# A change to a kernel

A Trainium2 kernel in raw Bass. Each change is traced through the code before it is run; then its result is given, and at the end why.

## The kernel

This version passes the check below. Parts that the changes do not touch are left out, as marked.

~~~python
from contextlib import ExitStack
import concourse.bass as bass
from concourse import mybir
F32 = mybir.dt.float32
F32R = mybir.dt.float32r
I32 = mybir.dt.int32
ALU = mybir.AluOpType
ACT = mybir.ActivationFunctionType
P = 128
LOOKED_UP = (6, 9, 15, 16, 17, 18, 20, 22, 25)
GATHERED = tuple(f for f in range(26) if f not in LOOKED_UP)
FEATURES = 1 + len(GATHERED) + len(LOOKED_UP)
ROWS = 1 + len(GATHERED)
LOOKUPS = len(LOOKED_UP)
PAIRS = FEATURES * (FEATURES - 1) // 2
LATER = FEATURES - 1
BANK = 512
TILES = 4
CHUNK = TILES * P
GROUP = 4
GROUPS = P // GROUP
TALL = GROUP * FEATURES
QUAD = 32
ACROSS = (GROUP - 1) * QUAD + QUAD - 4
TURN = BANK // P
TURNS = -(-ROWS // TURN)
UNIT = 8
UNITS = GROUPS // UNIT
COLS_TURNS = -(-LATER // TURN)
K_PAIRS = 3
PK = PAIRS // K_PAIRS
K1 = 1 + K_PAIRS
K_ROWS = 8
HOTS = LOOKUPS * K_ROWS
H1_SLOTS = 2
HOT_SLOTS = 4
ID_SLOTS = 2
RING_ROWS = 44
RING_TILES = 3
BLOCKS = {
    **{("unit", t, u): 4 for t in range(1, TILES) for u in range(UNITS)},
# ... lines 42 to 44 left out
FIRST_HOTS = ("unit", 0, 2)
LATE = 6
assert sum(BLOCKS.values()) == HOTS and sum(n for step, n in BLOCKS.items() if step[0] == "unit") == LATE * K_ROWS
STEPS = ([("unit", t, u) for t in range(TILES) for u in range(UNITS)] + [("columns", g) for g in range(COLS_TURNS)]
         + [("pairs", k) for k in range(K_PAIRS)] + [("layer1", n) for n in range(4)])
LAYER2_AFTER = ((), (0,), (), (1, 2))
DMA = 16
SPREAD = 112
def offset(row):
    return row * FEATURES - row * (row + 1) // 2
def turn_range(g):
    return g * TURN, min((g + 1) * TURN, ROWS)
def turns_before(u, awaited):
    if awaited and u >= UNITS - 1:
        return range(TURNS - 1, TURNS - 1 + (u == UNITS))
    return range(-(-u * TURNS // UNITS), min(-(-(u + 1) * TURNS // UNITS), TURNS))
def turns_until(row):
    return row // ROWS * TURNS + row % ROWS // TURN + 1
def blocks_before(step):
    return sum(BLOCKS.get(before, 0) for before in STEPS[:STEPS.index(step)])
def blocks_after(*step):
    return range(blocks_before(step), blocks_before(step) + BLOCKS.get(step, 0))
def hots_after(*step):
    ahead = [min(n + HOT_SLOTS, HOTS) for n in (blocks_before(step), blocks_before(step) + BLOCKS.get(step, 0))]
    if STEPS.index(step) <= STEPS.index(FIRST_HOTS):
        return range(ahead[1] if step == FIRST_HOTS else 0)
    return range(ahead[0], ahead[1])
def dlrm_tower(nc, dense, ids, ids_t, tables, w1, b1, w2, b2, w3, out):
    B, D = dense.shape
    H1, H2 = w1.shape[1], w2.shape[1]
    N1, N2 = H1 // P, H2 // P
    chunks = B // CHUNK
    RK = tables[LOOKED_UP[0]].shape[0] // K_ROWS
    assert D == P and PK * K_PAIRS == PAIRS and B % CHUNK == 0
    assert all(tables[f].shape[0] == RK * K_ROWS for f in LOOKED_UP) and K_ROWS % HOT_SLOTS == 0
    first_pair, dense_again = D, D + PAIRS
    ALL_TURNS, ALL_UNITS = TILES * TURNS, TILES * UNITS
    COLS_STEPS = (-(-COLS_TURNS // 2), COLS_TURNS // 2)
    with ExitStack() as ctx:
        def sb(name, shape, dt=F32):
            return ctx.enter_context(nc.sbuf_tensor(name, shape, dt))
        def sem(name):
            return ctx.enter_context(nc.semaphore(name))
        ident = sb("ident", [P, P])
        w1_hi = sb("w1_hi", [P, K1, H1], F32R)
        w1_lo = sb("w1_lo", [P, K1, H1], F32R)
        w2_hi = sb("w2_hi", [P, N1, H2], F32R)
        w2_lo = sb("w2_lo", [P, N1, H2], F32R)
# ... lines 93 to 95 left out
        table_hi = sb("table_hi", [RK, LOOKUPS, K_ROWS, D], F32R)
        table_lo = sb("table_lo", [RK, LOOKUPS, K_ROWS, D], F32R)
        row_number_int = sb("row_number_int", [RK, K_ROWS], I32)
        index = sb("index", [P, chunks * TILES, 26], I32)
        rows = sb("rows", [P, RING_ROWS, D])
        turned = sb("turned", [P, 2, GROUPS, TALL])
        table_ids = sb("table_ids", [P, ID_SLOTS, CHUNK], I32)
        one_hot = sb("one_hot", [RK, HOT_SLOTS, CHUNK], F32R)
        looked_up = sb("looked_up", [P, LOOKUPS, CHUNK])
        input_hi = sb("input_hi", [P, K1, CHUNK], F32R)
        input_lo = sb("input_lo", [P, K1, CHUNK], F32R)
        gram = sb("gram", [P, TILES * GROUPS, LATER])
        h1_hi = sb("h1_hi", [P, H1_SLOTS, CHUNK], F32R)
        h1_lo = sb("h1_lo", [P, H1_SLOTS, CHUNK], F32R)
        pairs = turned[:, (TILES - 1) % 2].rearrange("p i f -> p (i f)")[:, 0:GROUP * PAIRS].rearrange("p (q f) -> p q f", q=GROUP)
        late_room = gram[:].rearrange("p a f -> p (a f)")
        h2 = late_room[:, 0:N2 * CHUNK].rearrange("p (n b) -> p n b", n=N2)
        y = late_room[0:1, N2 * CHUNK:(N2 + 1) * CHUNK]
        y_unit = N2 * CHUNK // (UNIT * LATER)
        raw = [room[0:RK, n * K_ROWS * D:(n + 1) * K_ROWS * D]
               for room in (looked_up[:, 0:LOOKUPS - 2].rearrange("p s b -> p (s b)"), turned[:].rearrange("p a i f -> p (a i f)"))
               for n in range(room.shape[1] // (K_ROWS * D))][0:LOOKUPS]
        w1_raw = gram[:].rearrange("p a f -> p (a f)")[:, 0:(K1 + 1) * H1].rearrange("p (k n) -> p k n", k=K1 + 1)
        w2_raw = looked_up[:, LOOKUPS - 2:LOOKUPS].rearrange("p s b -> p (s b)")
        assert N1 * H2 == 2 * CHUNK
        turn_bank = [ctx.enter_context(nc.psum_tensor(f"turn_bank{i}", [P, TURN, P], F32)) for i in range(2)]
        gram_bank = [ctx.enter_context(nc.psum_tensor(f"gram_bank{i}", [P, BANK], F32)) for i in range(2)]
        spare_bank = ctx.enter_context(nc.psum_tensor("spare_bank", [P, BANK], F32))
        row_number = ctx.enter_context(nc.psum_tensor("row_number", [P, BANK], F32))
        late_bank = [ctx.enter_context(nc.psum_tensor(f"late_bank{i}", [P, BANK], F32)) for i in range(2)]
        ident_made = sem("ident_made")
        numbers_made = sem("numbers_made")
        numbers_ready = sem("numbers_ready")
        weights_loaded = sem("weights_loaded")
# ... lines 130 to 133 left out
        w1_merged = sem("w1_merged")
        w1_hi_made = sem("w1_hi_made")
        w1_lo_made = sem("w1_lo_made")
        w2_hi_made = sem("w2_hi_made")
        w2_lo_made = sem("w2_lo_made")
        index_loaded = [sem(f"index_loaded{i}") for i in range(2)]
        dense_loaded = [sem(f"dense_loaded{i}") for i in range(RING_TILES)]
        ids_loaded = [sem(f"ids_loaded{s}") for s in range(LOOKUPS)]
        gathered = [[sem(f"gathered{i}_{g}") for g in range(TURNS)] for i in range(RING_TILES)]
        one_hot_made = sem("one_hot_made")
        one_hot_used = sem("one_hot_used")
        found_copied = sem("found_copied")
        found_placed = sem("found_placed")
        rows_turned = sem("rows_turned")
        rows_copied = sem("rows_copied")
        gram_done = sem("gram_done")
        gaps_cleared = sem("gaps_cleared")
        gram_copied = [sem(f"gram_copied{i}") for i in range(2)]
        cols_turned = sem("cols_turned")
        cols_copied = [sem(f"cols_copied{i}") for i in range(2)]
# ... lines 154 to 157 left out
        dense_split = sem("dense_split")
# ... lines 159 to 169 left out
        weight_loads = [
            (w1_raw[:, 0, :], w1[0:D, :]),
            (w1_raw[0:PK, 1:K1, :], w1_rows),
            (w1_raw[:, K1, :], w1[dense_again:dense_again + D, :]),
            (w2_raw.rearrange("p (k n) -> p k n", k=N1), w2.rearrange("(k p) n -> p k n", p=P)),
            (w3_sb[:], w3),
            (b1_sb[:], b1),
            (b2_sb[:], b2),
        ]
        index_tiles = ids.rearrange("(n p) f -> p n f", p=P)
        dense_tiles = dense.rearrange("(n p) d -> n p d", p=P)
        free_bank = [bank[:] for bank in (*gram_bank, spare_bank)]
# ... lines 182 to 188 left out
        def copy_products(engine, c, n):
            mine = int(engine is nc.scalar)
            copy = nc.scalar.copy if mine else nc.vector.tensor_copy
            if n // 2 == y_unit // 2:
                engine.wait_ge(stored, (c + 1) * DMA)
            engine.wait_ge(gram_done, c * ALL_UNITS + n + 1)
            of = gram_bank[mine][0:ACROSS, 0:UNIT * LATER].rearrange("p (k f) -> p k f", k=UNIT)
            copy(gram[0:ACROSS, n * UNIT:(n + 1) * UNIT, :], of).then_inc(gram_copied[mine], 1)
        def copy_cols(engine, c, g):
            copy = nc.scalar.copy if g % 2 else nc.vector.tensor_copy
            if g < 2:
                engine.wait_ge(dense_split, (c + 2) * TILES)
            engine.wait_ge(cols_turned, c * COLS_TURNS + g + 1)
            for i in range(g * TURN, min((g + 1) * TURN, LATER)):
                of = cols_bank[g][:, i % TURN * P:(i % TURN + 1) * P].rearrange("p (q f) -> p q f", q=GROUP)
                last = copy(pairs[:, :, offset(i):offset(i + 1)], of[:, :, i + 1:FEATURES])
            last.then_inc(cols_copied[g % 2], 1)
        def found_bank(s):
            return late_bank[s % 2][:] if s < LATE else whole_turn_bank[(s + 1) % 2]
        def height(k):
            return P if k == 0 else PK
        block = ctx.enter_context(nc.Block())
        @block.sync
        def _(sp):
            def load_dense(c, t):
                n = c * TILES + t
                if n * ROWS >= RING_ROWS:
                    sp.wait_ge(rows_turned, turns_until(n * ROWS - RING_ROWS))
                sp.dma_start(rows[:, n * ROWS % RING_ROWS, :], dense_tiles[n]).then_inc(dense_loaded[n % RING_TILES], DMA)
            def load_ids(c, s):
                lookup = c * LOOKUPS + s
                if lookup >= ID_SLOTS:
                    sp.wait_ge(one_hot_made, (lookup - ID_SLOTS + 1) * K_ROWS)
                sp.dma_start(table_ids[:, lookup % ID_SLOTS, :],
                             ids_t[LOOKED_UP[s], c * CHUNK:(c + 1) * CHUNK].partition_broadcast(P)).then_inc(ids_loaded[s], DMA)
            def load_table(s):
                of = tables[LOOKED_UP[s]].rearrange("(p k) d -> p (k d)", k=K_ROWS)
                sp.dma_start(raw[s][0:SPREAD], of[0:SPREAD]).then_inc(table_loaded[s], DMA)
                sp.dma_start(raw[s][SPREAD:RK], of[SPREAD:RK]).then_inc(table_rest_loaded[s], DMA)
            def store(c):
                sp.wait_ge(y_copied, c + 2)
                sp.dma_start(out[c * CHUNK:(c + 1) * CHUNK, :].rearrange("b n -> n b"), y).then_inc(stored, DMA)
            sp.dma_start(index[:, 0:1, :], index_tiles[:, 0:1, :]).then_inc(index_loaded[0], DMA)
            load_ids(0, 0)
            load_table(0)
            load_dense(0, 0)
            sp.dma_start(index[:, 1:, :], index_tiles[:, 1:, :]).then_inc(index_loaded[1], DMA)
            load_table(1)
            load_ids(0, 1)
            for s in range(2, LOOKUPS):
                load_table(s)
            load_dense(0, 1)
            load_ids(0, ID_SLOTS)
            for to, of in weight_loads:
                sp.dma_start(to, of).then_inc(weights_loaded, DMA)
            load_dense(0, 2)
            for s in range(ID_SLOTS + 1, LOOKUPS):
                load_ids(0, s)
            load_dense(0, 3)
            for c in range(1, chunks):
                for s in range(ID_SLOTS):
# ... lines 250 to 257 left out
            store(chunks - 1)
            sp.wait_ge(stored, (chunks + 1) * DMA)
        @block.gpsimd
        def _(pool):
            pool.memset(ident[:], 0.0).then_inc(ident_made, 1)
            pool.iota(row_number_int[:], pattern=[[1, K_ROWS]], base=0, channel_multiplier=K_ROWS).then_inc(numbers_made, 1)
            pool.wait_ge(ident_made, 1)
            pool.affine_select(out=ident[:], in_=ident[:], compare_op=ALU.not_equal, fill=1.0, base=0,
                               pattern=[[-1, P]], channel_multiplier=1).then_inc(ident_made, 1)
            for t in range(chunks * TILES):
                if t < 2:
                    pool.wait_ge(index_loaded[t], DMA)
                for n, f in enumerate(GATHERED):
                    row = t * ROWS + n + 1
                    if row >= RING_ROWS and (n == 0 or (row - RING_ROWS) % ROWS % TURN == 0):
                        pool.wait_ge(rows_turned, turns_until(row - RING_ROWS))
                    pool.indirect_dma_start(
                        out=rows[:, row % RING_ROWS, :], out_offset=None, in_=tables[f],
                        in_offset=bass.IndirectOffsetOnAxis(ap=index[:, t, f:f + 1], axis=0),
                    ).then_inc(gathered[t % RING_TILES][(n + 1) // TURN], DMA)
        @block.tensor
        def _(pe):
            def look_up(c, blocks):
                for n in blocks:
                    s, k = divmod(n, K_ROWS)
                    if k == 0 and s >= LATE:
                        pe.wait_ge(rows_copied, (c + 1) * ALL_TURNS)
                    if k == 0 and s >= 2:
                        pe.wait_ge(found_copied, (c + 1) * LOOKUPS + s - 1)
                    pe.wait_ge(one_hot_made, c * HOTS + n + 1)
                    hot = one_hot[:, n % HOT_SLOTS, :]
                    bank = found_bank(s)
                    pe.matmul(bank, table_hi[:, s, k, :], hot, start=k == 0, stop=False)
                    pe.matmul(bank, table_lo[:, s, k, :], hot, start=False, stop=k == K_ROWS - 1).then_inc(one_hot_used, 1)
            def turn_rows(c, t, turns):
                tile = c * TILES + t
                i, times = tile % RING_TILES, tile // RING_TILES + 1
                for g in turns:
                    n = t * TURNS + g
                    f0, f1 = turn_range(g)
                    if g == 0:
                        pe.wait_ge(dense_loaded[i], times * DMA)
                        pe.wait_ge(found_copied, (c + 2) * LOOKUPS)
                    pe.wait_ge(gathered[i][g], times * DMA * (f1 - f0 - (g == 0)))
                    pe.wait_ge(rows_copied, (c + 1) * ALL_TURNS + n - 1)
                    for f in range(f0, f1):
                        last = pe.transpose(turn_bank[n % 2][:, f - f0, :], rows[:, (tile * ROWS + f) % RING_ROWS, :], ident[:])
                    last.then_inc(rows_turned, 1)
            def products(c, t, u):
                if u == 0:
                    pe.wait_ge(rows_copied, (c + 1) * ALL_TURNS + (t + 1) * TURNS)
                    pe.wait_ge(found_placed, (c + 1) * TILES + t + 1)
                n = t * UNITS + u
                pe.wait_ge(gram_copied[n % 2], (c + 1) * (ALL_UNITS // 2) + n // 2)
                for k in range(UNIT):
                    for q in range(GROUP):
                        sample = turned[:, t % 2, u * UNIT + k, q * FEATURES:(q + 1) * FEATURES]
                        last = pe.matmul(gram_bank[n % 2][q * QUAD:q * QUAD + FEATURES, k * LATER:(k + 1) * LATER],
                                         sample, sample[:, 0:LATER], start=True, stop=True)
                last.then_inc(gram_done, 1)
            def turn_products(c, g):
                if g == 0:
# ... lines 320 to 366 left out
            def layer3(c):
                for k in range(N2):
                    pe.wait_ge(h2_made, (c + 1) * N2 + k + 1)
                    last = pe.matmul(y_bank, w3_sb[:, k:k + 1], h2[:, k, :], start=k == 0, stop=k == N2 - 1)
                last.then_inc(y_summed, 1)
            def work_off(c, more):
                for t in range(TILES):
                    awaited = not more and t == TILES - 2
                    for u in range(UNITS):
                        if t + 1 < TILES:
                            turn_rows(c, t + 1, turns_before(u, awaited))
                        products(c, t, u)
                        if more:
                            if blocks_before(("unit", t, u)) == 0:
                                pe.wait_ge(y_copied, c + 1)
                            look_up(c + 1, blocks_after("unit", t, u))
                    if awaited:
                        turn_rows(c, t + 1, turns_before(UNITS, awaited))
                dense_ahead(c, 0, more)
                for g in range(COLS_TURNS):
                    turn_products(c, g)
                    if more:
                        if g == COLS_TURNS - 1:
                            pe.wait_ge(cols_copied[1], c * COLS_STEPS[1] + 1)
                        look_up(c + 1, blocks_after("columns", g))
                for k in range(K_PAIRS):
                    turn_pairs(c, k)
                    if more:
                        look_up(c + 1, blocks_after("pairs", k))
                dense_ahead(c, 1, more)
                for n in range(N1):
                    layer1(c, n)
                    if more:
                        look_up(c + 1, blocks_after("layer1", n))
                    for k in LAYER2_AFTER[n]:
                        layer2(c, k)
                if more:
                    turn_rows(c + 1, 0, range(0, 2))
                layer2(c, N1 - 1)
                if more:
                    turn_rows(c + 1, 0, range(2, TURNS))
                layer3(c)
            for s in range(LOOKUPS):
                pe.wait_ge(lo_made, s + 1)
                look_up(0, range(s * K_ROWS, (s + 1) * K_ROWS))
            pe.wait_ge(ident_made, 2)
            pe.wait_ge(gaps_cleared, 2)
            turn_rows(0, 0, range(TURNS))
            pe.wait_ge(weights_loaded, len(weight_loads) * DMA)
            pe.wait_ge(w1_lo_made, K1)
            pe.wait_ge(w2_lo_made, 1)
            for c in range(chunks - 1):
                work_off(c, True)
            work_off(chunks - 1, False)
        @block.scalar
        def _(act):
            def copy_found(c, blocks):
                for n in blocks:
                    s = n // K_ROWS
                    if n == K_ROWS - 1:
                        act.wait_ge(found_placed, (c + 1) * TILES)
                    if n % K_ROWS == K_ROWS - 1:
                        act.wait_ge(one_hot_used, (c + 1) * HOTS + n + 1)
                        bank = found_bank(s)
                        nc.scalar.copy(looked_up[:, s, :], bank).then_inc(found_copied, 1)
            def place_found(c, t):
                act.wait_ge(found_copied, (c + 2) * LOOKUPS)
                if t >= 2:
                    act.wait_ge(gram_done, c * ALL_UNITS + (t - 1) * UNITS)
                to = turned[:, t % 2].rearrange("p i (q f) -> p f q i", q=GROUP)[:, ROWS:FEATURES]
                of = looked_up[:, :, t * P:(t + 1) * P].rearrange("p s (q i) -> p s q i", q=GROUP)
                nc.scalar.copy(to, of).then_inc(found_placed, 1)
            def copy_rows(c, t, turns):
                for g in turns:
                    n = t * TURNS + g
                    if g == 0:
                        act.wait_ge(dense_split, (c + 1) * TILES + t - 1)
                    act.wait_ge(rows_turned, c * ALL_TURNS + n + 1)
                    f0, f1 = turn_range(g)
                    to = turned[:, t % 2].rearrange("p i (q f) -> p f q i", q=GROUP)
                    of = turn_bank[n % 2][:, 0:f1 - f0, :].rearrange("p f (q i) -> p f q i", q=GROUP)
                    nc.scalar.copy(to[:, f0:f1], of).then_inc(rows_copied, 1)
            def copy_pairs(c, k):
                act.wait_ge(pairs_turned, c * K_PAIRS + k + 1)
                nc.scalar.copy(input_hi[0:PK, 1 + k, :], pairs_bank[k][0:PK, :]).then_inc(pairs_hi_made, 1)
            def relu1(c, n):
                if n >= H1_SLOTS:
                    act.wait_ge(h1_used, c * (N1 - 1) + n - H1_SLOTS + 1)
                act.wait_ge(h1_summed, c * N1 + n + 1)
                for to, made in ((h1_hi[:, n % H1_SLOTS, :], h1_hi_made), (h1_bank[n], h1_made)):
                    nc.scalar.activation(to, h1_bank[n], ACT.Relu, bias=b1_sb[:, n:n + 1]).then_inc(made, 1)
            def relu2(c, n):
                act.wait_ge(h2_summed, c * N2 + n + 1)
                nc.scalar.activation(h2[:, n, :], h2_bank[n], ACT.Relu,
                                     bias=b2_sb[:, n:n + 1]).then_inc(h2_made, 1)
            def copy_output(c):
                act.wait_ge(y_summed, c + 1)
                nc.scalar.copy(y, y_bank).then_inc(y_copied, 1)
            def work_off(c, more):
                for t in range(TILES):
                    awaited = not more and t == TILES - 2
                    for u in range(UNITS):
                        if u == 0 and t == TILES - 2:
                            place_found(c, TILES - 1)
                            if more:
                                copy_found(c + 1, range(blocks_before(("unit", t, 0))))
                        if t + 1 < TILES:
                            copy_rows(c, t + 1, turns_before(u, awaited))
                        if u % 2:
                            copy_products(act, c, t * UNITS + u)
                        if u == 1 and t < TILES - 2:
                            place_found(c, t + 1)
                        if more and t >= TILES - 2:
                            copy_found(c + 1, blocks_after("unit", t, u))
                    if awaited:
                        copy_rows(c, t + 1, turns_before(UNITS, awaited))
                for g in range(COLS_TURNS):
                    if g % 2:
                        copy_cols(act, c, g)
                    if more:
                        copy_found(c + 1, blocks_after("columns", g))
                for k in range(K_PAIRS):
                    copy_pairs(c, k)
                    if more:
                        copy_found(c + 1, blocks_after("pairs", k))
                for n in range(N1):
                    relu1(c, n)
                    if more:
                        copy_found(c + 1, blocks_after("layer1", n))
                if more:
                    copy_rows(c + 1, 0, range(0, 2))
                    place_found(c + 1, 0)
                for n in range(N2):
                    relu2(c, n)
                if more:
                    copy_rows(c + 1, 0, range(2, TURNS))
                copy_output(c)
            act.sem_inc(rows_copied, ALL_TURNS)
            act.sem_inc(found_copied, LOOKUPS)
            act.sem_inc(found_placed, TILES)
            act.sem_inc(gram_copied[1], ALL_UNITS // 2)
            act.sem_inc(h2_made, N2)
            act.sem_inc(y_copied, 1)
            act.sem_inc(stored, DMA)
            for s in range(LOOKUPS):
                act.wait_ge(table_loaded[s], DMA)
                act.wait_ge(table_rest_loaded[s], DMA)
                nc.scalar.copy(table_hi[:, s].rearrange("p k d -> p (k d)"), raw[s]).then_inc(hi_made, 1)
            for s in range(LOOKUPS):
                if s == LOOKUPS - 2:
                    act.wait_ge(w2_lo_made, 1)
                copy_found(0, range(s * K_ROWS, (s + 1) * K_ROWS))
                if s == LOOKUPS - 3:
                    act.wait_ge(w1_merged, 1)
                    nc.scalar.copy(w2_hi[:].rearrange("p k n -> p (k n)"), w2_raw).then_inc(w2_hi_made, 1)
                    for k in range(K1):
                        nc.scalar.copy(w1_hi[0:height(k), k], w1_raw[0:height(k), k]).then_inc(w1_hi_made, 1)
            act.wait_ge(lo_made, LOOKUPS)
            act.wait_ge(w1_lo_made, K1)
            copy_rows(0, 0, range(TURNS))
            place_found(0, 0)
            for c in range(chunks - 1):
                work_off(c, True)
            work_off(chunks - 1, False)
        @block.vector
        def _(dve):
            def one_hots(c, blocks):
                for n in blocks:
                    s, k = divmod(n, K_ROWS)
                    if k == 0:
                        dve.wait_ge(ids_loaded[s], (c + 1) * DMA)
                    dve.wait_ge(one_hot_used, (c + 1) * HOTS + n - HOT_SLOTS + 1)
                    nc.vector.tensor_tensor(one_hot[:, n % HOT_SLOTS, :], table_ids[0:RK, (c * LOOKUPS + s) % ID_SLOTS, :],
                                            row_number[0:RK, k:k + 1].broadcast_to([RK, CHUNK]), ALU.is_equal).then_inc(one_hot_made, 1)
            def copy(to, of):
                return nc.vector.tensor_tensor(to, of, of, ALU.max)
            def split_dense(c, t):
                samples = slice(t * P, (t + 1) * P)
                dense_t = turned[:, t % 2].rearrange("p i (q f) -> p f q i", q=GROUP)[:, 0]
                hi, lo = (part[:, 0, samples].rearrange("p (q i) -> p q i", q=GROUP) for part in (input_hi, input_lo))
                copy(hi, dense_t).then_inc(dense_hi_made, 1)
                dve.wait_ge(dense_hi_made, c * TILES + t + 1)
                nc.vector.tensor_tensor(lo, dense_t, hi.bitcast(F32), ALU.subtract).then_inc(dense_split, 1)
            def split_pairs(c, k):
                dve.wait_ge(pairs_hi_made, c * K_PAIRS + k + 1)
                nc.vector.tensor_tensor(input_lo[0:PK, 1 + k, :], pairs_bank[k][0:PK, :],
                                        input_hi[0:PK, 1 + k, :].bitcast(F32), ALU.subtract).then_inc(pairs_split, 1)
            def split_h1(c, n):
                dve.wait_ge(h1_hi_made, c * N1 + n + 1)
                dve.wait_ge(h1_made, c * N1 + n + 1)
                nc.vector.tensor_tensor(h1_lo[:, n % H1_SLOTS, :], h1_bank[n],
                                        h1_hi[:, n % H1_SLOTS, :].bitcast(F32), ALU.subtract).then_inc(h1_split, 1)
            def work_off(c, more):
                for t in range(TILES):
                    for u in range(UNITS):
                        if u % 2 == 0:
                            copy_products(dve, c, t * UNITS + u)
                        if u + 1 == UNITS:
                            split_dense(c, t)
                        if more:
                            one_hots(c + 1, hots_after("unit", t, u))
                for g in range(COLS_TURNS):
                    if g % 2 == 0:
                        copy_cols(dve, c, g)
                    if more:
                        one_hots(c + 1, hots_after("columns", g))
                for k in range(K_PAIRS):
                    split_pairs(c, k)
                    if more:
                        one_hots(c + 1, hots_after("pairs", k))
                for n in range(N1):
                    if more:
                        one_hots(c + 1, hots_after("layer1", n))
                    split_h1(c, n)
            dve.sem_inc(gram_copied[0], ALL_UNITS // 2)
            dve.sem_inc(one_hot_used, HOTS)
            dve.sem_inc(dense_split, TILES)
            dve.wait_ge(numbers_made, 1)
            nc.vector.tensor_copy(row_number[0:RK, 0:K_ROWS], row_number_int[:]).then_inc(numbers_ready, 1)
            for i in range(2):
                nc.vector.memset(gram_bank[i][:, 0:UNIT * LATER], 0.0).then_inc(gaps_cleared, 1)
            dve.wait_ge(numbers_ready, 1)
            one_hots(0, range(HOT_SLOTS))
            for s in range(LOOKUPS):
                dve.wait_ge(hi_made, s + 1)
                nc.vector.tensor_tensor(table_lo[:, s].rearrange("p k d -> p (k d)"), raw[s],
                                        table_hi[:, s].rearrange("p k d -> p (k d)").bitcast(F32), ALU.subtract).then_inc(lo_made, 1)
                one_hots(0, range(max(HOT_SLOTS, s * K_ROWS), (s + 1) * K_ROWS))
                if s == LOOKUPS - 3:
                    dve.wait_ge(weights_loaded, len(weight_loads) * DMA)
                    nc.vector.tensor_tensor(w1_raw[:, 0], w1_raw[:, 0], w1_raw[:, K1], ALU.add).then_inc(w1_merged, 1)
                if s == LOOKUPS - 1:
                    dve.wait_ge(w2_hi_made, 1)
                    nc.vector.tensor_tensor(w2_lo[:].rearrange("p k n -> p (k n)"), w2_raw,
                                            w2_hi[:].rearrange("p k n -> p (k n)").bitcast(F32), ALU.subtract).then_inc(w2_lo_made, 1)
                    for k in range(K1):
                        dve.wait_ge(w1_hi_made, k + 1)
                        nc.vector.tensor_tensor(w1_lo[0:height(k), k], w1_raw[0:height(k), k],
                                                w1_hi[0:height(k), k].bitcast(F32), ALU.subtract).then_inc(w1_lo_made, 1)
            dve.wait_ge(w1_lo_made, K1)
            dve.wait_ge(lo_made, LOOKUPS)
            for c in range(chunks - 1):
                work_off(c, True)
            work_off(chunks - 1, False)
_TABLES = [f"tbl_{i}" for i in range(26)]
_INS = ["r_dense_features", "ids", *_TABLES, "W_top1", "b_top1", "W_top2", "b_top2", "W_top3"]
_BY_PARTITION = ("b_top1", "b_top2", "W_top3")
# ... lines 614 to 621 left out
def kernel(**inputs):
# ... lines 623 to 633 left out
    for name, a in given.items():
        a = _np.ascontiguousarray(a)
        arrays[f"in_{name}_dram"] = a
        args[name] = nc.dram_tensor(f"in_{name}_dram", a.shape, _mybir.dt.from_np(a.dtype), kind="ExternalInput").ap()
    shape = (given["r_dense_features"].shape[0], 1)
    out = nc.dram_tensor("out_0_dram", shape, F32, kind="ExternalOutput").ap()
# ... lines 640 to 644 left out
~~~

## The check

Each version is built for the chip and then run in the instruction-level simulator with its race detector on. The run must end, and the outputs must be finite and agree with the reference within bounds. A version can fail by a data race, a semaphore race, a deadlock, NaN or inf, wrong values, a read of memory that it has not written, or a refusal by the build. The simulator fills memory that was never written with NaN and refuses most reads of bytes that still belong to an earlier tile.

## Change 1, to the kernel above

~~~diff
--- before.py
+++ after.py
@@ -35,6 +35,8 @@
 H1_SLOTS = 2
 HOT_SLOTS = 4
 ID_SLOTS = 2
+ID_BANKS = 3
+FIRST_TILES = (0, 1, TILES)
 RING_ROWS = 44
 RING_TILES = 3
 BLOCKS = {
@@ -96,6 +98,7 @@
         table_hi = sb("table_hi", [RK, LOOKUPS, K_ROWS, D], F32R)
         table_lo = sb("table_lo", [RK, LOOKUPS, K_ROWS, D], F32R)
         row_number_int = sb("row_number_int", [RK, K_ROWS], I32)
+        row_number_sb = sb("row_number_sb", [RK, K_ROWS])
         index = sb("index", [P, chunks * TILES, 26], I32)
         rows = sb("rows", [P, RING_ROWS, D])
         turned = sb("turned", [P, 2, GROUPS, TALL])
@@ -108,16 +111,18 @@
         h1_hi = sb("h1_hi", [P, H1_SLOTS, CHUNK], F32R)
         h1_lo = sb("h1_lo", [P, H1_SLOTS, CHUNK], F32R)
         pairs = turned[:, (TILES - 1) % 2].rearrange("p i f -> p (i f)")[:, 0:GROUP * PAIRS].rearrange("p (q f) -> p q f", q=GROUP)
+        raw = [room[0:RK, n * K_ROWS * D:(n + 1) * K_ROWS * D]
+               for room in (looked_up[:, 0:LOOKUPS - 2].rearrange("p s b -> p (s b)"), turned[:].rearrange("p a i f -> p (a i f)"))
+               for n in range(room.shape[1] // (K_ROWS * D))][0:LOOKUPS]
         late_room = gram[:].rearrange("p a f -> p (a f)")
         h2 = late_room[:, 0:N2 * CHUNK].rearrange("p (n b) -> p n b", n=N2)
         y = late_room[0:1, N2 * CHUNK:(N2 + 1) * CHUNK]
         y_unit = N2 * CHUNK // (UNIT * LATER)
-        raw = [room[0:RK, n * K_ROWS * D:(n + 1) * K_ROWS * D]
-               for room in (looked_up[:, 0:LOOKUPS - 2].rearrange("p s b -> p (s b)"), turned[:].rearrange("p a i f -> p (a i f)"))
-               for n in range(room.shape[1] // (K_ROWS * D))][0:LOOKUPS]
-        w1_raw = gram[:].rearrange("p a f -> p (a f)")[:, 0:(K1 + 1) * H1].rearrange("p (k n) -> p k n", k=K1 + 1)
-        w2_raw = looked_up[:, LOOKUPS - 2:LOOKUPS].rearrange("p s b -> p (s b)")
-        assert N1 * H2 == 2 * CHUNK
+        w1_raw = late_room[:, 0:K1 * H1].rearrange("p (k n) -> p k n", k=K1)
+        w2_raw = late_room[:, K1 * H1:K1 * H1 + N1 * H2]
+        w1_again = looked_up[:, LOOKUPS - 3, :]
+        id_rows = table_ids[0:26, 0, :]
+        id_values = table_ids[0:26, 1, :].bitcast(F32)
         turn_bank = [ctx.enter_context(nc.psum_tensor(f"turn_bank{i}", [P, TURN, P], F32)) for i in range(2)]
         gram_bank = [ctx.enter_context(nc.psum_tensor(f"gram_bank{i}", [P, BANK], F32)) for i in range(2)]
         spare_bank = ctx.enter_context(nc.psum_tensor("spare_bank", [P, BANK], F32))
@@ -136,18 +141,22 @@
         w1_lo_made = sem("w1_lo_made")
         w2_hi_made = sem("w2_hi_made")
         w2_lo_made = sem("w2_lo_made")
-        index_loaded = [sem(f"index_loaded{i}") for i in range(2)]
+        index_loaded = [sem(f"index_loaded{i}") for i in range(len(FIRST_TILES))]
+        id_rows_loaded = sem("id_rows_loaded")
+        id_values_made = sem("id_values_made")
+        ids_spread = sem("ids_spread")
+        ids_copied = sem("ids_copied")
         dense_loaded = [sem(f"dense_loaded{i}") for i in range(RING_TILES)]
         ids_loaded = [sem(f"ids_loaded{s}") for s in range(LOOKUPS)]
         gathered = [[sem(f"gathered{i}_{g}") for g in range(TURNS)] for i in range(RING_TILES)]
         one_hot_made = sem("one_hot_made")
         one_hot_used = sem("one_hot_used")
         found_copied = sem("found_copied")
+        first_placed = sem("first_placed")
         found_placed = sem("found_placed")
         rows_turned = sem("rows_turned")
-        rows_copied = sem("rows_copied")
+        rows_copied = [sem(f"rows_copied{i}") for i in range(2)]
         gram_done = sem("gram_done")
-        gaps_cleared = sem("gaps_cleared")
         gram_copied = [sem(f"gram_copied{i}") for i in range(2)]
         cols_turned = sem("cols_turned")
         cols_copied = [sem(f"cols_copied{i}") for i in range(2)]
@@ -170,7 +179,7 @@
         weight_loads = [
             (w1_raw[:, 0, :], w1[0:D, :]),
             (w1_raw[0:PK, 1:K1, :], w1_rows),
-            (w1_raw[:, K1, :], w1[dense_again:dense_again + D, :]),
+            (w1_again, w1[dense_again:dense_again + D, :]),
             (w2_raw.rearrange("p (k n) -> p k n", k=N1), w2.rearrange("(k p) n -> p k n", p=P)),
             (w3_sb[:], w3),
             (b1_sb[:], b1),
@@ -203,6 +212,32 @@
                 of = cols_bank[g][:, i % TURN * P:(i % TURN + 1) * P].rearrange("p (q f) -> p q f", q=GROUP)
                 last = copy(pairs[:, :, offset(i):offset(i + 1)], of[:, :, i + 1:FEATURES])
             last.then_inc(cols_copied[g % 2], 1)
+        def copy_rows(engine, c, t, turns):
+            copy = nc.scalar.copy if engine is nc.scalar else nc.vector.tensor_copy
+            for g in turns:
+                n = t * TURNS + g
+                engine.wait_ge(dense_split, (c + 1) * TILES + t - 1)
+                engine.wait_ge(rows_turned, c * ALL_TURNS + n + 1)
+                f0, f1 = turn_range(g)
+                to = turned[:, t % 2].rearrange("p i (q f) -> p f q i", q=GROUP)
+                of = turn_bank[n % 2][:, 0:f1 - f0, :].rearrange("p f (q i) -> p f q i", q=GROUP)
+                copy(to[:, f0:f1], of).then_inc(rows_copied[n % 2], 1)
+        def place_found(engine, c, t):
+            copy, placed = (nc.scalar.copy, found_placed) if engine is nc.scalar else (nc.vector.tensor_copy, first_placed)
+            engine.wait_ge(found_copied, (c + 2) * LOOKUPS)
+            if t >= 2:
+                engine.wait_ge(gram_done, c * ALL_UNITS + (t - 1) * UNITS)
+            to = turned[:, t % 2].rearrange("p i (q f) -> p f q i", q=GROUP)[:, ROWS:FEATURES]
+            of = looked_up[:, :, t * P:(t + 1) * P].rearrange("p s (q i) -> p s q i", q=GROUP)
+            copy(to, of).then_inc(placed, 1)
+        def wait_all_rows(engine, turns):
+            for i in range(2):
+                if (turns + 1 - i) // 2 > 0:
+                    engine.wait_ge(rows_copied[i], (turns + 1 - i) // 2)
+        def id_bank(s):
+            return free_bank[s % ID_BANKS][0:RK, :]
+        def id_slot(s):
+            return looked_up[0:RK, LOOKUPS - 2 + (s + 1) % 2, :]
         def found_bank(s):
             return late_bank[s % 2][:] if s < LATE else whole_turn_bank[(s + 1) % 2]
         def height(k):
@@ -217,8 +252,7 @@
                 sp.dma_start(rows[:, n * ROWS % RING_ROWS, :], dense_tiles[n]).then_inc(dense_loaded[n % RING_TILES], DMA)
             def load_ids(c, s):
                 lookup = c * LOOKUPS + s
-                if lookup >= ID_SLOTS:
-                    sp.wait_ge(one_hot_made, (lookup - ID_SLOTS + 1) * K_ROWS)
+                sp.wait_ge(one_hot_made, max(lookup - ID_SLOTS + 1, LOOKUPS) * K_ROWS)
                 sp.dma_start(table_ids[:, lookup % ID_SLOTS, :],
                              ids_t[LOOKED_UP[s], c * CHUNK:(c + 1) * CHUNK].partition_broadcast(P)).then_inc(ids_loaded[s], DMA)
             def load_table(s):
@@ -228,22 +262,22 @@
             def store(c):
                 sp.wait_ge(y_copied, c + 2)
                 sp.dma_start(out[c * CHUNK:(c + 1) * CHUNK, :].rearrange("b n -> n b"), y).then_inc(stored, DMA)
-            sp.dma_start(index[:, 0:1, :], index_tiles[:, 0:1, :]).then_inc(index_loaded[0], DMA)
-            load_ids(0, 0)
+            def load_index(i):
+                first, end = [*FIRST_TILES, chunks * TILES][i:i + 2]
+                sp.dma_start(index[:, first:end, :], index_tiles[:, first:end, :]).then_inc(index_loaded[i], DMA)
+            load_index(0)
+            sp.dma_start(id_rows, ids_t[:, 0:CHUNK]).then_inc(id_rows_loaded, DMA)
             load_table(0)
             load_dense(0, 0)
-            sp.dma_start(index[:, 1:, :], index_tiles[:, 1:, :]).then_inc(index_loaded[1], DMA)
-            load_table(1)
-            load_ids(0, 1)
-            for s in range(2, LOOKUPS):
+            load_index(1)
+            for s in range(1, LOOKUPS):
                 load_table(s)
-            load_dense(0, 1)
-            load_ids(0, ID_SLOTS)
+                if s == 4:
+                    load_dense(0, 1)
             for to, of in weight_loads:
                 sp.dma_start(to, of).then_inc(weights_loaded, DMA)
+            load_index(2)
             load_dense(0, 2)
-            for s in range(ID_SLOTS + 1, LOOKUPS):
-                load_ids(0, s)
             load_dense(0, 3)
             for c in range(1, chunks):
                 for s in range(ID_SLOTS):
@@ -265,8 +299,8 @@
             pool.affine_select(out=ident[:], in_=ident[:], compare_op=ALU.not_equal, fill=1.0, base=0,
                                pattern=[[-1, P]], channel_multiplier=1).then_inc(ident_made, 1)
             for t in range(chunks * TILES):
-                if t < 2:
-                    pool.wait_ge(index_loaded[t], DMA)
+                if t in FIRST_TILES:
+                    pool.wait_ge(index_loaded[FIRST_TILES.index(t)], DMA)
                 for n, f in enumerate(GATHERED):
                     row = t * ROWS + n + 1
                     if row >= RING_ROWS and (n == 0 or (row - RING_ROWS) % ROWS % TURN == 0):
@@ -281,7 +315,7 @@
                 for n in blocks:
                     s, k = divmod(n, K_ROWS)
                     if k == 0 and s >= LATE:
-                        pe.wait_ge(rows_copied, (c + 1) * ALL_TURNS)
+                        wait_all_rows(pe, c * ALL_TURNS)
                     if k == 0 and s >= 2:
                         pe.wait_ge(found_copied, (c + 1) * LOOKUPS + s - 1)
                     pe.wait_ge(one_hot_made, c * HOTS + n + 1)
@@ -299,14 +333,18 @@
                         pe.wait_ge(dense_loaded[i], times * DMA)
                         pe.wait_ge(found_copied, (c + 2) * LOOKUPS)
                     pe.wait_ge(gathered[i][g], times * DMA * (f1 - f0 - (g == 0)))
-                    pe.wait_ge(rows_copied, (c + 1) * ALL_TURNS + n - 1)
+                    if c * ALL_TURNS + n >= 2:
+                        pe.wait_ge(rows_copied[n % 2], (c * ALL_TURNS + n) // 2)
                     for f in range(f0, f1):
                         last = pe.transpose(turn_bank[n % 2][:, f - f0, :], rows[:, (tile * ROWS + f) % RING_ROWS, :], ident[:])
                     last.then_inc(rows_turned, 1)
             def products(c, t, u):
                 if u == 0:
-                    pe.wait_ge(rows_copied, (c + 1) * ALL_TURNS + (t + 1) * TURNS)
-                    pe.wait_ge(found_placed, (c + 1) * TILES + t + 1)
+                    wait_all_rows(pe, c * ALL_TURNS + (t + 1) * TURNS)
+                    if t == 0:
+                        pe.wait_ge(first_placed, c + 1)
+                    else:
+                        pe.wait_ge(found_placed, c * (TILES - 1) + t)
                 n = t * UNITS + u
                 pe.wait_ge(gram_copied[n % 2], (c + 1) * (ALL_UNITS // 2) + n // 2)
                 for k in range(UNIT):
@@ -406,11 +444,23 @@
                 if more:
                     turn_rows(c + 1, 0, range(2, TURNS))
                 layer3(c)
+            def spread_ids(s):
+                if s == 0:
+                    pe.wait_ge(ident_made, 2)
+                    pe.wait_ge(id_values_made, 1)
+                if s >= ID_BANKS:
+                    pe.wait_ge(ids_copied, s - ID_BANKS + 1)
+                f = LOOKED_UP[s]
+                pe.matmul(id_bank(s), ident[0:26, f:f + 1].broadcast_to([26, RK]), id_values,
+                          start=True, stop=True).then_inc(ids_spread, 1)
+            for s in range(ID_BANKS):
+                spread_ids(s)
             for s in range(LOOKUPS):
                 pe.wait_ge(lo_made, s + 1)
                 look_up(0, range(s * K_ROWS, (s + 1) * K_ROWS))
-            pe.wait_ge(ident_made, 2)
-            pe.wait_ge(gaps_cleared, 2)
+                if s + ID_BANKS < LOOKUPS:
+                    spread_ids(s + ID_BANKS)
+            pe.wait_ge(ids_copied, LOOKUPS)
             turn_rows(0, 0, range(TURNS))
             pe.wait_ge(weights_loaded, len(weight_loads) * DMA)
             pe.wait_ge(w1_lo_made, K1)
@@ -423,29 +473,13 @@
             def copy_found(c, blocks):
                 for n in blocks:
                     s = n // K_ROWS
-                    if n == K_ROWS - 1:
-                        act.wait_ge(found_placed, (c + 1) * TILES)
+                    if n == K_ROWS - 1 and c > 0:
+                        act.wait_ge(first_placed, c)
+                        act.wait_ge(found_placed, c * (TILES - 1))
                     if n % K_ROWS == K_ROWS - 1:
                         act.wait_ge(one_hot_used, (c + 1) * HOTS + n + 1)
                         bank = found_bank(s)
                         nc.scalar.copy(looked_up[:, s, :], bank).then_inc(found_copied, 1)
-            def place_found(c, t):
-                act.wait_ge(found_copied, (c + 2) * LOOKUPS)
-                if t >= 2:
-                    act.wait_ge(gram_done, c * ALL_UNITS + (t - 1) * UNITS)
-                to = turned[:, t % 2].rearrange("p i (q f) -> p f q i", q=GROUP)[:, ROWS:FEATURES]
-                of = looked_up[:, :, t * P:(t + 1) * P].rearrange("p s (q i) -> p s q i", q=GROUP)
-                nc.scalar.copy(to, of).then_inc(found_placed, 1)
-            def copy_rows(c, t, turns):
-                for g in turns:
-                    n = t * TURNS + g
-                    if g == 0:
-                        act.wait_ge(dense_split, (c + 1) * TILES + t - 1)
-                    act.wait_ge(rows_turned, c * ALL_TURNS + n + 1)
-                    f0, f1 = turn_range(g)
-                    to = turned[:, t % 2].rearrange("p i (q f) -> p f q i", q=GROUP)
-                    of = turn_bank[n % 2][:, 0:f1 - f0, :].rearrange("p f (q i) -> p f q i", q=GROUP)
-                    nc.scalar.copy(to[:, f0:f1], of).then_inc(rows_copied, 1)
             def copy_pairs(c, k):
                 act.wait_ge(pairs_turned, c * K_PAIRS + k + 1)
                 nc.scalar.copy(input_hi[0:PK, 1 + k, :], pairs_bank[k][0:PK, :]).then_inc(pairs_hi_made, 1)
@@ -467,19 +501,19 @@
                     awaited = not more and t == TILES - 2
                     for u in range(UNITS):
                         if u == 0 and t == TILES - 2:
-                            place_found(c, TILES - 1)
+                            place_found(act, c, TILES - 1)
                             if more:
                                 copy_found(c + 1, range(blocks_before(("unit", t, 0))))
                         if t + 1 < TILES:
-                            copy_rows(c, t + 1, turns_before(u, awaited))
+                            copy_rows(act, c, t + 1, turns_before(u, awaited))
                         if u % 2:
                             copy_products(act, c, t * UNITS + u)
                         if u == 1 and t < TILES - 2:
-                            place_found(c, t + 1)
+                            place_found(act, c, t + 1)
                         if more and t >= TILES - 2:
                             copy_found(c + 1, blocks_after("unit", t, u))
                     if awaited:
-                        copy_rows(c, t + 1, turns_before(UNITS, awaited))
+                        copy_rows(act, c, t + 1, turns_before(UNITS, awaited))
                 for g in range(COLS_TURNS):
                     if g % 2:
                         copy_cols(act, c, g)
@@ -494,37 +528,47 @@
                     if more:
                         copy_found(c + 1, blocks_after("layer1", n))
                 if more:
-                    copy_rows(c + 1, 0, range(0, 2))
-                    place_found(c + 1, 0)
+                    copy_rows(act, c + 1, 0, (0,))
                 for n in range(N2):
                     relu2(c, n)
                 if more:
-                    copy_rows(c + 1, 0, range(2, TURNS))
+                    copy_rows(act, c + 1, 0, (2, 4))
                 copy_output(c)
-            act.sem_inc(rows_copied, ALL_TURNS)
             act.sem_inc(found_copied, LOOKUPS)
-            act.sem_inc(found_placed, TILES)
             act.sem_inc(gram_copied[1], ALL_UNITS // 2)
             act.sem_inc(h2_made, N2)
             act.sem_inc(y_copied, 1)
             act.sem_inc(stored, DMA)
-            for s in range(LOOKUPS):
+            def round_table(s):
                 act.wait_ge(table_loaded[s], DMA)
                 act.wait_ge(table_rest_loaded[s], DMA)
                 nc.scalar.copy(table_hi[:, s].rearrange("p k d -> p (k d)"), raw[s]).then_inc(hi_made, 1)
-            for s in range(LOOKUPS):
-                if s == LOOKUPS - 2:
-                    act.wait_ge(w2_lo_made, 1)
-                copy_found(0, range(s * K_ROWS, (s + 1) * K_ROWS))
-                if s == LOOKUPS - 3:
+            def copy_ids(s):
+                if s >= 2:
+                    act.wait_ge(one_hot_made, (s - 1) * K_ROWS)
+                act.wait_ge(ids_spread, s + 1)
+                nc.scalar.copy(id_slot(s), id_bank(s)).then_inc(ids_copied, 1)
+            round_table(0)
+            copy_ids(0)
+            round_table(1)
+            copy_ids(1)
+            round_table(2)
+            round_table(3)
+            for s in range(2, LOOKUPS):
+                copy_ids(s)
+                if s - 2 == LOOKUPS - 3:
                     act.wait_ge(w1_merged, 1)
-                    nc.scalar.copy(w2_hi[:].rearrange("p k n -> p (k n)"), w2_raw).then_inc(w2_hi_made, 1)
-                    for k in range(K1):
-                        nc.scalar.copy(w1_hi[0:height(k), k], w1_raw[0:height(k), k]).then_inc(w1_hi_made, 1)
+                copy_found(0, range((s - 2) * K_ROWS, (s - 1) * K_ROWS))
+                if s + 2 < LOOKUPS:
+                    round_table(s + 2)
+            nc.scalar.copy(w2_hi[:].rearrange("p k n -> p (k n)"), w2_raw).then_inc(w2_hi_made, 1)
+            for k in range(K1):
+                nc.scalar.copy(w1_hi[0:height(k), k], w1_raw[0:height(k), k]).then_inc(w1_hi_made, 1)
+            copy_found(0, range((LOOKUPS - 2) * K_ROWS, HOTS))
             act.wait_ge(lo_made, LOOKUPS)
+            copy_rows(act, 0, 0, (0, 2, 4))
+            act.wait_ge(w2_lo_made, 1)
             act.wait_ge(w1_lo_made, K1)
-            copy_rows(0, 0, range(TURNS))
-            place_found(0, 0)
             for c in range(chunks - 1):
                 work_off(c, True)
             work_off(chunks - 1, False)
@@ -534,10 +578,18 @@
                 for n in blocks:
                     s, k = divmod(n, K_ROWS)
                     if k == 0:
-                        dve.wait_ge(ids_loaded[s], (c + 1) * DMA)
+                        if c == 0:
+                            dve.wait_ge(ids_copied, s + 1)
+                        else:
+                            dve.wait_ge(ids_loaded[s], c * DMA)
                     dve.wait_ge(one_hot_used, (c + 1) * HOTS + n - HOT_SLOTS + 1)
-                    nc.vector.tensor_tensor(one_hot[:, n % HOT_SLOTS, :], table_ids[0:RK, (c * LOOKUPS + s) % ID_SLOTS, :],
-                                            row_number[0:RK, k:k + 1].broadcast_to([RK, CHUNK]), ALU.is_equal).then_inc(one_hot_made, 1)
+                    hot = one_hot[:, n % HOT_SLOTS, :]
+                    if c == 0:
+                        last = nc.vector.tensor_scalar(hot, id_slot(s), row_number_sb[:, k:k + 1], None, ALU.is_equal)
+                    else:
+                        last = nc.vector.tensor_tensor(hot, table_ids[0:RK, (c * LOOKUPS + s) % ID_SLOTS, :],
+                                                       row_number[0:RK, k:k + 1].broadcast_to([RK, CHUNK]), ALU.is_equal)
+                    last.then_inc(one_hot_made, 1)
             def copy(to, of):
                 return nc.vector.tensor_tensor(to, of, of, ALU.max)
             def split_dense(c, t):
@@ -578,33 +630,38 @@
                     if more:
                         one_hots(c + 1, hots_after("layer1", n))
                     split_h1(c, n)
+                if more:
+                    place_found(dve, c + 1, 0)
+                    copy_rows(dve, c + 1, 0, (1, 3))
             dve.sem_inc(gram_copied[0], ALL_UNITS // 2)
             dve.sem_inc(one_hot_used, HOTS)
             dve.sem_inc(dense_split, TILES)
+            dve.wait_ge(id_rows_loaded, DMA)
+            nc.vector.tensor_copy(id_values, id_rows).then_inc(id_values_made, 1)
             dve.wait_ge(numbers_made, 1)
             nc.vector.tensor_copy(row_number[0:RK, 0:K_ROWS], row_number_int[:]).then_inc(numbers_ready, 1)
-            for i in range(2):
-                nc.vector.memset(gram_bank[i][:, 0:UNIT * LATER], 0.0).then_inc(gaps_cleared, 1)
-            dve.wait_ge(numbers_ready, 1)
+            nc.vector.tensor_copy(row_number_sb[:], row_number_int[:]).then_inc(numbers_ready, 1)
+            dve.wait_ge(numbers_ready, 2)
             one_hots(0, range(HOT_SLOTS))
             for s in range(LOOKUPS):
                 dve.wait_ge(hi_made, s + 1)
                 nc.vector.tensor_tensor(table_lo[:, s].rearrange("p k d -> p (k d)"), raw[s],
                                         table_hi[:, s].rearrange("p k d -> p (k d)").bitcast(F32), ALU.subtract).then_inc(lo_made, 1)
                 one_hots(0, range(max(HOT_SLOTS, s * K_ROWS), (s + 1) * K_ROWS))
-                if s == LOOKUPS - 3:
+                if s == LOOKUPS - 2:
                     dve.wait_ge(weights_loaded, len(weight_loads) * DMA)
-                    nc.vector.tensor_tensor(w1_raw[:, 0], w1_raw[:, 0], w1_raw[:, K1], ALU.add).then_inc(w1_merged, 1)
-                if s == LOOKUPS - 1:
-                    dve.wait_ge(w2_hi_made, 1)
-                    nc.vector.tensor_tensor(w2_lo[:].rearrange("p k n -> p (k n)"), w2_raw,
-                                            w2_hi[:].rearrange("p k n -> p (k n)").bitcast(F32), ALU.subtract).then_inc(w2_lo_made, 1)
-                    for k in range(K1):
-                        dve.wait_ge(w1_hi_made, k + 1)
-                        nc.vector.tensor_tensor(w1_lo[0:height(k), k], w1_raw[0:height(k), k],
-                                                w1_hi[0:height(k), k].bitcast(F32), ALU.subtract).then_inc(w1_lo_made, 1)
+                    nc.vector.tensor_tensor(w1_raw[:, 0], w1_raw[:, 0], w1_again, ALU.add).then_inc(w1_merged, 1)
+            dve.wait_ge(w2_hi_made, 1)
+            nc.vector.tensor_tensor(w2_lo[:].rearrange("p k n -> p (k n)"), w2_raw,
+                                    w2_hi[:].rearrange("p k n -> p (k n)").bitcast(F32), ALU.subtract).then_inc(w2_lo_made, 1)
+            for k in range(K1):
+                dve.wait_ge(w1_hi_made, k + 1)
+                nc.vector.tensor_tensor(w1_lo[0:height(k), k], w1_raw[0:height(k), k],
+                                        w1_hi[0:height(k), k].bitcast(F32), ALU.subtract).then_inc(w1_lo_made, 1)
             dve.wait_ge(w1_lo_made, K1)
             dve.wait_ge(lo_made, LOOKUPS)
+            place_found(dve, 0, 0)
+            copy_rows(dve, 0, 0, (1, 3))
             for c in range(chunks - 1):
                 work_off(c, True)
             work_off(chunks - 1, False)
~~~

### Trace

1. Hunks in order.
- Constants `ID_BANKS`, `FIRST_TILES`, and SBUF `row_number_sb`.
- `w1_raw`/`w2_raw` move into `late_room`; `w1_again` is `looked_up` slot 6; `id_rows`/`id_values` view `table_ids`.
- Semaphores: third `index_loaded`, `id_rows_loaded`, `id_values_made`, `ids_spread`, `ids_copied`, `first_placed`; `rows_copied` becomes a pair; `gaps_cleared` goes.
- `copy_rows`/`place_found` take an engine; `wait_all_rows`, `id_bank`, `id_slot` appear.
- SP: chunk 0's ids come as one 26-row load; the load order changes.
- Pool: waits at tiles 0, 1, 4.
- PE: new `rows_copied` waits, `spread_ids`.
- ACT: a rearranged prologue.
- DVE: `tensor_scalar` one-hots in chunk 0, no memset, and tile 0's placement and odd turns.

2. Shapes. FEATURES = 27, ROWS = 18, TURNS = 5, UNITS = 4, LATER = 26, PAIRS = 351, PK = 117, K1 = 4. `LAYER2_AFTER` gives N1 = 4, so H1 = 512; the old assert gives H2 = 256. `late_room` has 128*26 = 3328 columns; `w1_raw` takes 0..2047 and `w2_raw` 2048..3071, which fits. Raw tables 0..2 occupy `looked_up` slots 0..5 and tables 3..8 occupy `turned`. Slot 6 is `w1_again`, and slots 7, 8 are id slots, so the initial loads do not overlap.

3. SBUF growth is 32 B per partition. The large tensors sum to about 217,600 B, plus `chunks*416` for the index; `chunks` is not printed. The passing version already fits within the 229,376 B of a partition, and 32 B is lost only if it sat at the edge.

4. Id spreading. `id_rows` holds 26 int32 rows in slot 0; DVE converts them to float32 in slot 1 after `id_rows_loaded`. PE waits `ident_made` 2 and `id_values_made` 1. Column f of the identity, broadcast over RK columns, selects id row f onto every output partition. Both operands are float32 with K = 26 from partition 0, and 512 output columns are one bank: legal. Values are 1.0 times an integer plus zeros, so they stay exact.

5. Bank reuse. `spread_ids(3)` writes gram_bank0 after `ids_copied` 1; s = 8 writes the spare bank after `ids_copied` 6. Chunk 0 lookups use the late banks for s < 6 and turn banks afterwards, so no overlap. `pe.wait_ge(ids_copied, LOOKUPS)` precedes all products.

6. Does the prologue lock? ACT: tables 0, 1 with ids 0, 1, then tables 2, 3. `copy_ids(2)` needs `one_hot_made` 8 and `ids_spread` 3. DVE makes hots 0..3 after `ids_copied` 1, table_lo 0, then hots 4..7 as PE uses hots 0..3; PE needs only `lo_made` 1. That moves. Middle, s = 4: `one_hot_made` 24 needs table 2, ids 2 and `found_copied` 9+1, all given earlier; `ids_spread` 5 follows `look_up` 1. Last, s = 8: `one_hot_made` 56 needs PE in lookup 6, which waits `found_copied` 14, and copies 0..5 bring it to 15. Then ACT waits `w1_merged`; DVE must finish hots 56..63, PE's lookup 7 waits `found_copied` 15, present. `copy_found(6)` makes it 16, releasing lookup 8. DVE then meets `w2_hi_made`, which ACT gives without needing DVE. No cycle.

7. Does a found copy overwrite live ids or weights? Slot 7 is written after `one_hot_used` 72+64, hence after lookup 7's one-hots read it. Slot 8 waits 72+72. Slot 6 waits `w1_merged`. Slot 8's ids 2 replace ids 0 after `one_hot_made` 8. Slots 0..5 are protected by lookups waiting for `lo_made`.

8. Later ids. `load_ids(1, 0)` waits max(8, 9)*8 = 72, after every chunk-0 hot and therefore every spread of `id_values`. Lookup 11 waits 80, which frees lookup 9's slot. `ids_loaded[s]` at chunk c is awaited at c*16, matching the absent chunk-0 load. The caller in the omitted SP lines is not visible.

9. The removed memset covered gap partitions: `copy_products` reads `gram_bank[..][0:124, 0:208]`, while products write only 27 rows per quadrant. Who writes rows 27..31 now? The id matmuls write `[0:RK, :]` of both gram banks, all 512 columns. This needs RK >= 124. RK is not printed; `SPREAD = 112` with a remainder and K_ROWS = 8 suits RK = 125 (1000 rows), but this is inference. The gap values are finite ids; the start=True products touch data only at their own outputs. `copy_cols` reads only `i + 1:FEATURES`, so gap columns are discarded.

10. `rows_copied`. Twenty turns per chunk keep parity. Turn n = 5 of chunk 0 waits `rows_copied[1]` >= 2, which is turns 1 and 3; n = 6 waits `[0]` >= 3. Chunk 1's first odd turn, global 21, waits 10. For 5 turns `wait_all_rows` asks 3 and 2. DVE and ACT both increment `[1]`; can ACT's count stand in for DVE's? ACT copies turn 5 only after `rows_turned`, which PE raises after seeing 2. The next chunk's DVE copies follow `[1]` >= 10 likewise. Each threshold therefore has one ordered set of increments.

11. Placement counts. ACT places tiles 1..3, so `c*3 + t` is right; DVE places tile 0, so `first_placed` is c+1. `copy_found(c)` waits c and 3c, protecting `looked_up` from both readers.

12. DVE at a chunk's end writes `turned[:, 0]`. Its chunk-c readers are tile 2's products, finished before tile 3's `gram_done` that DVE awaited, and `split_dense(c, 2)`, covered by `dense_split` in `copy_cols`. `pairs` lies in half 1. In the prologue DVE holds `lo_made` 9, and lo follows hi. ACT writes features of even turns beside DVE's odd ones: disjoint elements, and distinct PSUM banks (0 and 1).

13. Chunk turnover. PE turns 0, 1, runs layer2, then turns 2..4. ACT copies turn 0, runs relu2, then 2 and 4; DVE copies 1 and 3 after `split_h1(3)`. Turn 3 waits DVE's copy of 1, turn 4 ACT's copy of 2; layer3 and `copy_output` come after. All proceed. `place_found` waits for founds whose last hots precede `split_h1(3)`.

14. Gram aliasing. ACT waits `w2_lo_made` and `w1_lo_made`; DVE's first gram write waits `gram_done`, behind PE's wait on both. `weights_loaded` reaches ACT through `w1_merged`. Pool: tiles 1..3 are under semaphore 1 and tile 4 under semaphore 2, sent before `load_dense(0, 3)` blocks.

15. Operands. `tensor_scalar` takes float32 ids with an [RK, 1] float32 scalar after `numbers_ready` 2; its output is 0 or 1. DVE reads only `turn_bank` as its one PSUM input. `turn_products`, `dense_ahead`, `layer1` and the exact bank aliases are partly unseen.

16. Forecast: a pass. The riskiest access is `copy_products` reading gap partitions without the memset; the `pe.matmul(id_bank(s), ...)` line closes it provided RK is at least 124. Residual risk: that number and the unseen lines.

Verdict before the run: it passes the check (chance of passing: 84 in 100).

### Result

The version passed the check. It also gave the right result on a Trainium2 chip.

## Why change 1 passed

A near version failed with a data race:

~~~text
RaceCondition: Single-core race (core 0)
WRITE(looked_up) without proper synchronization with prior op WRITE(looked_up) that updates weights_loaded to 48, but this WRITE only waited on weights_loaded >= 0. The prior op is SDMA packets on HWDGE queue of SP (qSPDynamicHW) engines 0,1,2,3,4,5,6,7,8,9,10,11,12,13,14,15 (#25 on engine 0).
Prior Instruction I-77 :  SP DMACopy out=[dt.float32@looked_up_set+3072:[[4608, 128], [1, 512]]] in=[dt.float32@in_W_top1_dram_set+245248:[[512, 128], [1, 512]]] queue=qSPDynamicHW mode=Copy oob_is_err=True cce_op=AluOpType.bypass single_packet=False ant_dge_precooked=True  update:S[weights_loaded]+=16
[cut]
~~~

From that version to this one:

~~~diff
--- before.py
+++ after.py
@@ -557,8 +557,9 @@
             for s in range(2, LOOKUPS):
                 copy_ids(s)
+                if s - 2 == LOOKUPS - 3:
+                    act.wait_ge(w1_merged, 1)
                 copy_found(0, range((s - 2) * K_ROWS, (s - 1) * K_ROWS))
                 if s + 2 < LOOKUPS:
                     round_table(s + 2)
-            act.wait_ge(w1_merged, 1)
             nc.scalar.copy(w2_hi[:].rearrange("p k n -> p (k n)"), w2_raw).then_inc(w2_hi_made, 1)
             for k in range(K1):
~~~

The tightest place is `looked_up` slot 6. The change loads the second dense part of `w1` into `w1_again = looked_up[:, LOOKUPS - 3, :]`, and DVE later adds it into `w1_raw[:, 0]`. ACT's `copy_found` for lookup 6 overwrites the same 512 columns. Its `one_hot_used` wait orders it after PE's matmuls, not after the SP load or DVE's add.

The passing line is `act.wait_ge(w1_merged, 1)`, issued at `s - 2 == LOOKUPS - 3` (s = 8) before that copy. DVE increments `w1_merged` from the add itself, after `weights_loaded` reaches 7*16 = 112, so one wait covers the DMA's write and DVE's read.

The near version issued this wait after the loop. Its message names I-77, the load of W_top1 to `looked_up_set+3072` (6*512), which brings `weights_loaded` to 48, the third load. The later WRITE had `weights_loaded >= 0`. Its instruction is cut off; likely it is ACT's copy into slot 6.

The earlier wait causes no cycle: DVE's add needs the hots through 63; PE's lookup 7 needs `found_copied` 15, which copies 0 to 5 supply. In the kernel before the change this part of `w1` lay in `gram`, so slot 6 had no such load. The rule comes from the code and the message: separate queues need a semaphore wait.

The trace in hindsight. The forecast was right. Step 7 decided it with "Slot 6 waits `w1_merged`", and step 6 showed that the wait closes no cycle; step 16 ranked the gap partitions higher instead. Step 15 is false in "DVE reads only `turn_bank` as its one PSUM input": `one_hots` also reads `row_number`, and `copy_products` reads `gram_bank`. Recounted, the other figures hold, the SBUF sum of about 217,600 B among them. Step 9 rested on a guess that RK is at least 124; the passing run settles that the unwritten-gap failure does not occur. Steps 8 and 15 left SP's omitted lines and `turn_products`, `dense_ahead` and `layer1` open; the pass shows no fault there.

To carry over. When a weight load is moved into a buffer that a later prologue copy overwrites, check that the copy's engine waits for the load's last reader before that copy, and not merely before its own first use of the weights.
